# A change to a kernel

A Trainium2 kernel in raw Bass. Each change is traced through the code before it is run; then its result is given, and at the end why.

## The inputs

From the reference program:

~~~python
kernel_name = 'mk_seq_preln_d2_jaxref_r8_4c7b14'
~~~

The reference program's inputs, by name, type and shape:

~~~text
L0_attn_z: float32 [4, 1024, 128]
L0_attn_W_qkv: float32 [384, 128]
L0_ffn_w_gate: float32 [352, 128]
L0_ffn_w_up: float32 [352, 128]
L0_ffn_w_down: float32 [128, 352]
L1_attn_w_qkv: float32 [384, 128]
L1_attn_w_out: float32 [128, 128]
L1_attn_b_out: float32 [128]
L1_ffn_router_w: float32 [128, 8]
L1_ffn_w1: float32 [8, 128, 512]
L1_ffn_w2: float32 [8, 512, 128]
L1_ffn_bias: float32 [1, 1, 128]
~~~

## The kernel

This version passes the check below. Parts that the changes do not touch are left out, as marked.

~~~python
from contextlib import ExitStack
import numpy as np
import concourse.bass as bass
from concourse import mybir
F32 = mybir.dt.float32
BF16 = mybir.dt.bfloat16
I32 = mybir.dt.int32
U32 = mybir.dt.uint32
ALU = mybir.AluOpType
ACT = mybir.ActivationFunctionType
AX = mybir.AxisListType
B, N, D = 4, 1024, 128
H, DH = 16, 8
P = 128
TOK = B * N
T = TOK // P
TB = N // P
CH = 512
NCH = TOK // CH
TC = CH // P
HG = 4
G = B * H // HG
VH = DH + 1
VW = 32
# ... lines 25 to 27 left out
SCALE = float(DH) ** -0.5
I = 352
FC = [(0, 128), (128, 128), (256, 96)]
QB = 16
E = 8
F = 512
FE = F // P
CAP = TOK // E
SLOTS = 2 * E * CAP
ROW = D + 3
WHO = D + 2
# ... lines 39 to 45 left out
class Chain:
    def __init__(self, engine, sem):
        self.engine, self.sem, self.n = engine, sem, 0
    def inc(self, instruction):
        self.n += 1
        instruction.then_inc(self.sem, 1)
        return self.n
    def link(self, instruction):
        self.engine.wait_ge(self.sem, self.inc(instruction))
def bc(ap, n):
    return ap.unsqueeze(2).broadcast_to([ap.shape[0], ap.shape[1], n])
class Program:
    def __init__(self, nc, ctx):
        self.nc, self.ctx = nc, ctx
        self.X = ctx.enter_context(nc.sbuf_tensor("X", [P, T, D], F32))
# ... lines 61 to 68 left out
        self.taken = nc.dram_tensor("tokens_taken", [SLOTS, ROW], F32, kind="Internal").ap()
        self.made = [nc.dram_tensor(f"tokens_made{k}", [TOK, D], F32, kind="Internal").ap() for k in range(2)]
class FfnWeights:
    def __init__(self, p, c):
        nc = p.nc
        def sb(name, shape):
            return c.enter_context(nc.sbuf_tensor(name, shape, F32))
# ... lines 76 to 81 left out
        self.s_w = c.enter_context(nc.semaphore("ffn_weights_loaded"))
# ... lines 83 to 111 left out
        ch = self.steps
# ... lines 113 to 130 left out
def load_phase(p, x, fw, w_gate, w_up, w_down):
    nc = p.nc
    with ExitStack() as c:
        s_x = [c.enter_context(nc.semaphore(f"batch_loaded{b}")) for b in range(B)]
        s_c = c.enter_context(nc.semaphore("constants_made"))
# ... lines 136 to 178 left out
def project_phase(p, w_qkv, stacks, fw):
# ... lines 180 to 182 left out
    RING = 3
    STORES = 5
    with ExitStack() as c:
        def sb(name, shape, dt=F32):
            return c.enter_context(nc.sbuf_tensor(tag + name, shape, dt))
        def sem(name):
            return c.enter_context(nc.semaphore(name))
        mv, rstd = sb("mv", [P, T, 2]), sb("rstd", [P, T])
        xn, xt = sb("xn", [P, T, D]), sb("xt", [P, TOK])
        raw, w = sb("raw", [P, 3, D]), sb("w", [P, 3, D])
        rest = sb("rest", [P, RING, CH])
# ... lines 194 to 196 left out
        s_std, s_d = sem("std_taken"), sem("dve_steps")
# ... lines 198 to 200 left out
        s_w, s_wt, s_wk = sem("weights_loaded"), sem("weights_turned"), sem("weights_kept")
# ... lines 202 to 206 left out
        U = len(units)
# ... lines 208 to 215 left out
        def _(pe):
# ... lines 217 to 220 left out
            def bank(u):
                if u >= 2:
                    pe.wait_ge(s_tk, u - 1)
                return psT[u % 2]
# ... lines 225 to 343 left out
class Plain(Values):
    CLEARS = 6
    SETS = 3
    def __init__(self, p, c, values):
# ... lines 348 to 352 left out
        self.rest = [[c.enter_context(nc.sbuf_tensor(f"plain_rest{n}_{i}", [P, HG // 2, N], BF16))
# ... lines 354 to 391 left out
        for to, src in self.top_copies(g):
            sp.dma_start(to, src).then_inc(self.s_lt[g % self.SETS], 16)
    def load_rests(self, sp, g):
        for to, src in self.rest_copies(g):
# ... lines 396 to 425 left out
def softmax_phase(p, stacks, rotary, fw):
# ... lines 427 to 431 left out
    RING = 3
# ... lines 433 to 438 left out
        for half in range(HALVES):
# ... lines 440 to 450 left out
    with ExitStack() as c:
        def sb(name, shape, dt=F32):
            return c.enter_context(nc.sbuf_tensor(name, shape, dt))
        def sem(name):
            return c.enter_context(nc.semaphore(name))
# ... lines 456 to 461 left out
        rd, y = sb("rden", [P, TB * HG]), sb("quotients", [P, TB * HG, DH])
        psS = [c.enter_context(nc.psum_tensor(f"psS{i}", [P, CH], F32)) for i in range(RING)]
        psM = [c.enter_context(nc.psum_tensor(f"psM{i}", [P, 2, CH], F32)) for i in range(2)]
        psO = c.enter_context(nc.psum_tensor("psO", [P, CH], F32))
        s_sh = sem("shift_loaded")
        s_s, s_e = sem("scores_made"), sem("exps_done")
        s_av, s_ev = sem("halves_summed"), sem("sums_kept")
# ... lines 469 to 477 left out
        def _(pe):
# ... lines 479 to 501 left out
            def two_scores(g, half, i):
                cq, j = half // TB, half % TB
# ... lines 504 to 515 left out
            def av(g, half, part):
                n = g * HALVES + half
                cq, j = half // TB, half % TB
# ... lines 519 to 549 left out
            def earlier(g, half, part):
# ... lines 551 to 575 left out
        def _(act):
# ... lines 577 to 581 left out
            for g in range(G):
                for half in range(HALVES):
# ... lines 584 to 586 left out
                    for i, h in enumerate(HEADS):
                        u = n * HG + i
                        act.wait_ge(s_s, u + 1)
                        act.activation(pr[n % SLOTS_P][:, h, :], psS[u % RING][:, :], ACT.Exp,
                                       scale=SCALE).then_inc(s_e, 1)
# ... lines 592 to 597 left out
        def _(dve):
# ... lines 599 to 626 left out
            def merge(g):
                n = use["merge", g, 0]
                b, hg = g // HG, g % HG
                ps = psM[n % 2][:, :, :].rearrange("p e (x w) -> p (e x) w", w=VW)
# ... lines 631 to 637 left out
                xs = p.X[:, b * TB:(b + 1) * TB, hg * HG * DH:(hg + 1) * HG * DH]
                dve.tensor_tensor(xs, xs, y[:, :, :].rearrange("p (t h) d -> p t (h d)", t=TB), ALU.add).then_inc(s_mg, 1)
# ... lines 640 to 674 left out
WIDE = [(0, [[(0, 0)], [(1, 0), (3, CH - P)]]),
# ... lines 676 to 680 left out
NDEN = HG * TB
QUAD_ORDER = [("wide", 0), ("lone", 0), ("wide", 1), ("wide", 2), ("wide", 3), ("lone", 1)]
def causal_order():
    seq, d = [], 0
# ... lines 685 to 691 stand in the diff
    at, free = {}, 0
    for i, num in enumerate(NUMS):
        kind, n, h = num
        if kind == "wide" and h < HG - 1:
            continue
        free = max(free, seq.index(num) + 3)
# ... lines 698 to 702 left out
    ch.link(dve.tensor_reduce(amax, v, AX.X, ALU.max, apply_absolute_value=True))
# ... lines 704 to 715 left out
def paced(tasks, banks, kept, patient=()):
    left, done, order = list(tasks), {}, []
    names = {t[0] for t in left}
    vector, bank, now = 0.0, [0.0] * banks, 0.0
    while left:
        best = None
        for t in left:
            label, kind, cost, needs, first = t
            if any(x in names and x not in done for x in needs):
                continue
            ready = max([first] + [done[x] for x in needs if x in done])
            if kind == "slot":
                at = max(ready, min(bank))
                begin = max(vector, at + REACH)
            elif kind == "vector":
                at = begin = max(ready, vector)
            else:
                at = begin = ready
            key = begin - (URGENT if label[0] == "m" and ready <= vector else 0.0) + (PATIENT if label in patient else 0.0)
            if best is None or key < best[0]:
                best = (key, begin, at, t)
        _, begin, at, t = best
        label, kind, cost, needs, first = t
        while kept and kept[0] <= begin:
            kept.pop(0)
            if kind != "other":
                begin += 0.75 / UNIT
        end = begin + (cost / UNIT if kind != "pause" else cost)
        if kind in ("slot", "vector"):
            vector = end
        if kind == "slot":
            bank[bank.index(min(bank))] = end + 0.5
        done[label] = end
        if label[0] != "send":
            now = max(now, at)
        if label[0] == "d" and banks == 1:
            order.append((now, ("d_head",) + label[1:]))
            now += 1.0
        order.append((begin if label[0] == "send" else now, label))
        left.remove(t)
    return sorted(order, key=lambda x: x[0])
def middle_tasks(n, U):
    tasks = [(("norm", n, "f"), "vector", 3.8, [("s", n - 1, 1, 1), ("v", n - 1, 1)], 0.0)]
    for c in range(2):
        tasks.append((("apply", n, "f", c), "vector", 1.4, [("norm", n, "f")], 0.0))
        tasks.append((("round_x", n, c), "vector", 5.0, [("apply", n, "f", c)], 0.0))
        tasks.append((("x", n, c), "slot", 0.7, [("round_x", n, c)], 0.0))
    for t in range(TB):
        tasks.append((("g", n, t), "slot", 0.5, [("x", n, t // TC)], 0.0))
    tasks.append((("silu", n), "other", 6.0, [("g", n, t) for t in range(TB)], 0.0))
    for t in range(TB):
        tasks.append((("u", n, t), "slot", 0.5, [("silu", n)], 0.0))
        if t % 2:
            tasks.append((("round_h", n, t // 2), "vector", 7.0, [("u", n, t), ("u", n, t - 1)], 0.0))
    for c in range(2):
        for t in range(c * TC, (c + 1) * TC):
            tasks.append((("h", n, t), "slot", 0.55, [("round_h", n, t // 2), ("d", n, c - 1)], 0.0))
        tasks.append((("d", n, c), "slot", 0.7, [("h", n, t) for t in range(c * TC, (c + 1) * TC)], 0.0))
        tasks.append((("stats", n, c), "vector", 1.2, [("d", n, c)], 0.0))
    tasks.append((("norm", n, "p"), "vector", 3.8, [("stats", n, 0), ("stats", n, 1)], 0.0))
    for c in range(2):
        tasks.append((("apply", n, "p", c), "vector", 1.4, [("norm", n, "p")], 0.0))
        tasks.append((("px", n, c), "slot", 0.7, [("apply", n, "p", c)], 0.0))
    earlier = []
    for c in range(2):
        for k in range(2):
            tasks.append((("a", n, c, k), "slot", 2.5, [("px", n, c)] + earlier, 0.0))
            tasks.append((("s", n, c, k), "slot", 3.0, [("a", n, c, k)], 0.0))
            earlier = [("s", n, c, k)]
        tasks.append((("v", n, c), "slot", 0.7, [("px", n, c)], 0.0))
    last = [("s", n, c, k) for c in range(2) for k in range(2)] + [("v", n, c) for c in range(2)]
# ... lines 787 to 814 stand in the diff
                            send[:, b % 2, i, :], None, bounds_check=SLOTS - 1, oob_is_err=False).then_inc(s_sent[k][b % 2], 16)
def late_phase(p, fw, stacks, send, slots, experts, s_sent, rotary, w_qkv, w_out, b_out, router):
    nc = p.nc
    seq = causal_order()
    sums = causal_sums(seq)
    U = len(seq)
# ... lines 821 to 827 stand in the diff
    kept = sorted(g * U + u for g in range(G) for u in after)
    merge_at = max(after) - U + 2.0
    tasks, patient = [], set()
# ... lines 831 to 844 stand in the diff
        n0 = len(bank_of)
        for _, label in plan:
            if label[0] in SLOT_KINDS:
                k = len(bank_of)
# ... lines 849 to 851 left out
                earlier.append(max((x for x in range(k) if bank_of[x] == bank_of[k]), default=None))
    LEAD_SLOTS = sum(1 for _, x in plans[0] if x[0] in SLOT_KINDS)
    by_act, kept_at, counts = set(), {}, {"dve": 0, "act": 0}
    for label, k in use.items():
# ... lines 856 to 858 left out
        engine = "act" if act_keeps else "dve"
        counts[engine] += 1
        kept_at[label] = (engine, counts[engine])
    slot_label = list(use)
    lead_kept = {e: max(kept_at[x][1] for x in slot_label[:LEAD_SLOTS] if kept_at[x][0] == e) for e in ("act", "dve")}
    rows_at, units, hq_at = {}, [], {}
    for plan in plans:
        for _, label in plan:
            if label[0] == "round_x":
                rows_at["x", label[1], label[2]] = len(rows_at) + 1
            if label[0] == "apply" and label[2] != "f":
                rows_at["px" if label[2] == "p" else "rt", label[1], label[3]] = len(rows_at) + 1
            if label[0] in ("a", "s"):
                units.append(label)
# ... lines 873 to 878 stand in the diff
        def sem(name):
            return c.enter_context(nc.semaphore(name))
        values = sb("late_values", [P, 2 * HG, TB, HG * DH])
        pr = [sb(f"cprobs{i}", [P, HG, 2, CH]) for i in range(2)]
        ex = [sb(f"exps{i}", [P, 2, CH], BF16) for i in range(EX)]
        O = [sb(f"rotary_sums{i}", [P, N]) for i in range(2)]
        den = sb("den", [P, G * NDEN])
# ... lines 886 to 894 left out
        rest = area[:, 2 * CH:4 * CH].rearrange("p (b n) -> p b n", b=2)
        PART = PARTS * CH // 2
        part = [x.bitcast(BF16).rearrange("p (j n) -> p j n", j=PARTS) for x in (
            area[:, 4 * CH:4 * CH + PART], ht_area[:, 0:PART], ht_area[:, PART:2 * PART])]
        w = sb("l_w", [P, 5, D])
# ... lines 900 to 906 stand in the diff
        top, total = sb("r_top", [P, TB]), sb("r_total", [P, TB])
        lg, e = sb("r_logits", [P, TB, E]), sb("r_ex", [P, TB, E])
        best, which = sb("r_best", [P, TB, 8]), sb("r_which", [P, TB, 8], U32)
        whichf = sb("r_whichf", [P, 2, TB])
        hot, before = sb("r_hot", [P, 2, TB, E]), sb("r_before", [P, 2, TB, E])
        taken, pos, full = sb("r_taken", [P, 2, E]), sb("r_pos", [P, 2, TB]), sb("r_full", [P, 2, TB])
        psS = [c.enter_context(nc.psum_tensor(f"cpsS{i}", [P, 2, CH], F32)) for i in range(3)]
        psO = c.enter_context(nc.psum_tensor("cpsO", [P, CH], F32))
        psB = c.enter_context(nc.psum_tensor("cpsB", [P, CH], F32))
        banks = [psB[:, :]] + [psS[i][:, j, :] for i in range(3) for j in range(2)]
        raw = y[:, 0:4, :]
        s_f, s_kd, s_ka = sem("banks_filled"), sem("banks_kept_by_dve"), sem("banks_kept_by_act")
        s_d, s_rows, s_si, s_hq = sem("dve_steps"), sem("rows_ready"), sem("gates_made"), sem("hidden_quantised")
        s_y, s_p1, s_p2 = sem("quotients_ready"), sem("part1_made"), sem("part2_made")
        s_st = [sem(f"parts_stored{i}") for i in range(STORES)]
        s_vk, s_sub, s_ex = sem("values_kept"), sem("logits_shifted"), sem("choice_exps_done")
        s_hot, s_slot, s_c, s_who = sem("choices_made"), sem("slots_made"), sem("constants_made"), sem("token_numbers_made")
        s_w, s_tab, s_wt, s_wk = sem("weights_loaded"), sem("tables_loaded"), sem("weights_turned"), sem("weights_kept")
        s_s, s_e = sem("cscores_made"), sem("cexps_done")
        s_av, s_ev, s_oz = sem("chunks_summed"), sem("csums_kept"), sem("psO_cleared")
# ... lines 927 to 929 left out
        def bank(label):
            return banks[bank_of[use[label]]]
        def wait_kept(engine, label):
            by, count = kept_at[label]
# ... lines 934 to 939 stand in the diff
        def _(pe):
            begun = set()
            def part_of(g, cq, j, h, out):
                a = first_column(cq, j)
                kr, qr = stacks.stacks[3][g % 2], stacks.stacks[2][g % 2]
                diagonal = j >= TC * cq
                ins = pe.matmul(out, kr[:, h, j * P:(j + 1) * P], qr[:, h, cq * CH + a:(cq + 1) * CH],
# ... lines 947 to 951 left out
            def scores(g, u):
                n = g * U + u
                kind, x, y_ = seq[u]
                if n >= 3:
                    pe.wait_ge(s_e, n - 2)
# ... lines 957 to 962 left out
                elif kind == "wide":
                    cq, halves = WIDE[x]
# ... lines 965 to 973 left out
            def chunk_sum(g, kind, x, chunk):
                if kind == "wide":
                    cq, halves = WIDE[x]
                    parts = halves[chunk]
                    last = place[kind, x, HG - 1]
                else:
                    cq, parts, last = x, [(TC * x + 2, 0)], place[kind, x, 0]
                pe.wait_ge(s_e, g * U + last + 1)
                if (kind, x, chunk) == ("wide", 0, 0):
                    pe.wait_ge(stacks.s_v, g + 1)
                if chunk == 0 and kind == "wide" and x < 2 and (g or x):
                    pe.wait_ge(s_ev, g * 2 + x)
# ... lines 986 to 999 left out
            def fill(label):
# ... lines 1001 to 1005 left out
                if earlier[use[whole]] is not None and whole not in begun:
                    wait_kept(pe, slot_label[earlier[use[whole]]])
# ... lines 1008 to 1011 left out
                if kind in ("x", "px", "rt"):
                    pe.wait_ge(s_rows, rows_at[label])
# ... lines 1014 to 1028 left out
                elif kind in ("a", "s"):
                    cc, k = label[2:]
                    wait_kept(pe, ("px", n, cc))
                    ins = pe.matmul(to[:, :], w[:, k if kind == "a" else 3 + k, :], xt[:, cc * CH:(cc + 1) * CH],
                                    start=True, stop=True)
                elif kind == "v":
                    wait_kept(pe, ("px", n, label[2]))
                    for i in range(TC):
# ... lines 1037 to 1043 stand in the diff
                elif kind == "fy":
                    pe.wait_ge(s_y, 2 * n + label[2] + 1)
                    for i in range(TC):
                        ins = pe.transpose(to[:, i * P:(i + 1) * P], y[:, label[2] * TC + i, :], p.ident[:, :])
                elif kind == "fo":
                    wait_kept(pe, ("fy", n, label[2]))
                    for i in range(TC):
                        ins = pe.matmul(to[:, i * P:(i + 1) * P], yt[:, i * P:(i + 1) * P], wo[:, :], start=True, stop=True)
                elif kind == "l":
                    wait_kept(pe, ("rt", n, label[2]))
# ... lines 1054 to 1064 stand in the diff
            pe.wait_ge(fw.s_wq, 2)
            for j, (at, width) in enumerate(FC):
                ins = pe.transpose(banks[1][0:width, j * P:(j + 1) * P], fw.rawd[:, at:at + width], p.ident[:, :])
            ins.then_inc(s_wt, 1)
            for k in range(2):
                for j, (at, width) in enumerate(FC):
                    ins = pe.transpose(banks[2 + k][:, at:at + width], fw.raw[0:width, 3 * k + j, :], p.ident[0:width, 0:width])
                ins.then_inc(s_wt, 1)
            pe.wait_ge(s_w, 16 * 4)
            for t in range(4):
                ins = pe.transpose(banks[4][:, t * P:(t + 1) * P], raw[:, t, :], p.ident[:, :])
            ins.then_inc(s_wt, 1)
# ... lines 1077 to 1080 left out
            pe.wait_ge(s_kd, lead_kept["dve"])
# ... lines 1082 to 1097 left out
            pe.wait_ge(s_e, G * U)
# ... lines 1099 to 1101 left out
        def _(act):
            def keep_weights():
                act.wait_ge(s_wt, 1)
                act.activation(wd[:, 0:2, :], banks[1][:, 0:2 * P].rearrange("p (c d) -> p c d", c=2), ACT.Copy).then_inc(s_wk, 1)
                last = FC[2][1]
                act.activation(wd[0:last, 2, :], banks[1][0:last, 2 * P:3 * P], ACT.Copy).then_inc(s_wk, 1)
                for k in range(2):
                    act.wait_ge(s_wt, k + 2)
                    act.activation(wg[:, k, :], banks[2 + k][:, 0:I], ACT.Copy).then_inc(s_wk, 1)
                act.wait_ge(s_wt, 4)
# ... lines 1112 to 1120 left out
                act.activation(wo[:, :], banks[4][:, 3 * D:4 * D], ACT.Copy).then_inc(s_wk, 1)
            def work(label):
                kind, n = label[:2]
                if kind == "silu" and n:
# ... lines 1125 to 1132 stand in the diff
                        cc = label[2]
                        if kind == "px":
                            wait_read(act, ("u", n, cc * TC + TC - 1))
                        act.activation(xt[:, cc * CH:(cc + 1) * CH], bank(label), ACT.Copy).then_inc(s_ka, 1)
                    elif kind == "g":
                        act.activation(gate[:, label[2], :], bank(label)[:, 0:I], ACT.Silu).then_inc(s_ka, 1)
                    else:
                        t = label[2]
                        if t >= TC:
                            wait_read(act, ("d", n, t // TC - 1))
                        act.activation(ht[:, t % HTS, :, :], bank(label)[:, 0:3 * P].rearrange("p (c d) -> p c d", c=3),
                                       ACT.Copy).then_inc(s_ka, 1)
            def exps(g, u):
# ... lines 1146 to 1157 stand in the diff
                older, other = QUAD_ORDER[quad - 2], g if quad >= 2 else g - 1
                if y_ == 0 and other >= 0:
                    act.wait_ge(s_av, other * SUMS + done[older[0], older[1], 1 if older[0] == "wide" else 0])
                act.wait_ge(s_s, n + 1)
                if kind == "wide":
                    act.activation(pr[quad % 2][:, y_, :, :], psS[n % 3][:, :, :], ACT.Exp, scale=SCALE).then_inc(s_e, 1)
                else:
                    act.activation(pr[quad % 2][:, :, 0, 0:LONE],
                                   psS[n % 3][:, :, :].rearrange("p b (h n) -> p (b h) n", n=LONE), ACT.Exp,
                                   scale=SCALE).then_inc(s_e, 1)
# ... lines 1168 to 1171 left out
            for g in range(G):
                for u in range(U):
                    exps(g, u)
                    while todo and todo[0][0] <= g * U + u:
                        work(todo.pop(0)[1])
            for _, label in todo:
                work(label)
            for _, label in plans[2]:
                work(label)
        @block.vector
# ... lines 1182 to 1190 stand in the diff
                for i, t in enumerate(ts):
                    ch.inc(dve.bn_aggr(mv[:, i, :], p.stats[:, t, :]))
                dve.wait_ge(s_d, ch.n)
                ch.link(dve.tensor_scalar(ve[:, :], mv[:, :, 1], EPS, None, ALU.add))
                ch.link(dve.tensor_scalar(rstd[:, :].bitcast(I32), ve[:, :].bitcast(I32), -0.5, RSQRT_BITS, ALU.mult, ALU.add))
                ch.link(dve.tensor_scalar(ve[:, :], ve[:, :], -0.5, None, ALU.mult))
                for _ in range(3):
                    ch.link(dve.tensor_tensor(tmp[:, :], rstd[:, :], rstd[:, :], ALU.mult))
                    ch.link(dve.tensor_tensor(tmp[:, :], tmp[:, :], ve[:, :], ALU.mult))
                    ch.link(dve.scalar_tensor_tensor(rstd[:, :], tmp[:, :], 1.5, rstd[:, :], ALU.add, ALU.mult))
            def apply(n, kind, cc):
                mv, rstd = means[kind == "r"], stds[kind == "r"]
# ... lines 1203 to 1218 left out
                else:
                    ins.then_inc(s_rows, 1)
# ... lines 1221 to 1224 left out
            def round_rows(n, cc):
# ... lines 1226 to 1230 left out
                dve.tensor_tensor(rows, rows, bc(amax[:, 0:nb], QB), ALU.mult).then_inc(s_rows, 1)
                applied.append((n, "x", cc))
                rounded.append((s_rows, len(applied)))
            def round_hidden(n, i):
                after_last_round()
                dve.wait_ge(s_kd, max(kept_at["u", n, 2 * i][1], kept_at["u", n, 2 * i + 1][1]))
                rows = gate[:, 2 * i:2 * i + 2, :].rearrange("p t (n q) -> p (t n) q", q=QB)
                ch.link(round_fp4(dve, ch, rows, amax[:, :], rs[:, :], magic[:, :].rearrange("p (n q) -> p n q", q=QB)))
                dve.tensor_tensor(rows, rows, bc(amax[:, :], QB), ALU.mult).then_inc(s_hq, 1)
                rounded.append((s_hq, hq_at[n, i]))
            def add_rows(n, cc, label):
                xs = p.X[:, n * TB + cc * TC:n * TB + (cc + 1) * TC, :].rearrange("p t d -> p (t d)")
                dve.tensor_tensor(xs, xs, bank(label), ALU.add).then_inc(s_kd, 1)
# ... lines 1244 to 1246 left out
            def two_parts(u, src, release):
# ... lines 1248 to 1256 left out
                else:
                    ins.then_inc(s_kd, 1)
                    dve.wait_ge(s_kd, release)
                dve.tensor_copy(at[:, 1, :], rest[:, u % 2, :]).then_inc(s_p1, 1)
            def plain_unit(label):
# ... lines 1262 to 1264 left out
                ch.link(dve.tensor_tensor(rot[:, :], bank(label), tab[:, 0, at:at + CH], ALU.mult))
                two_parts(unit_at[label], bank(label), kept_at[label][1])
            def turned_unit(label):
                n, cc, k = label[1:]
                at = cc * CH
                dve.tensor_tensor(rot2[:, :], bank(label), tab[:, 1, at:at + CH], ALU.mult).then_inc(s_kd, 1)
                dve.wait_ge(s_kd, kept_at[label][1])
                ch.link(dve.tensor_tensor(rot[:, :], rot[:, :], rot2[:, :], ALU.add))
                two_parts(unit_at[label], rot[:, :], None)
# ... lines 1274 to 1290 stand in the diff
                dve.tensor_tensor(to, src, r, ALU.mult).then_inc(s_kd, 1)
# ... lines 1292 to 1349 stand in the diff
                    round_rows(n, label[2])
                elif kind == "round_h":
                    round_hidden(n, label[2])
                elif kind == "stats":
                    dve.wait_ge(s_kd, kept_at["d", n, label[2]][1])
# ... lines 1355 to 1371 stand in the diff
                        else:
                            wait_read(dve, ("v", n - 1, cc))
                            wait_read(dve, ("s", n - 1, cc, 1))
                        dve.tensor_copy(xt[:, cc * CH:(cc + 1) * CH], bank(label)).then_inc(s_kd, 1)
                    elif kind == "g":
# ... lines 1377 to 1379 left out
                        dve.tensor_copy(gate[:, cc, :], bank(label)[:, 0:I]).then_inc(s_kd, 1)
                    elif kind == "u":
# ... lines 1382 to 1385 left out
                        dve.tensor_tensor(gate[:, cc, :], gate[:, cc, :], bank(label)[:, 0:I], ALU.mult).then_inc(s_kd, 1)
                    elif kind == "h":
                        if cc >= TC:
                            wait_read(dve, ("d", n, 0))
                        dve.tensor_copy(ht[:, cc % HTS, :, :], bank(label)[:, 0:3 * P].rearrange("p (c d) -> p c d", c=3)
                                        ).then_inc(s_kd, 1)
# ... lines 1392 to 1397 left out
                    elif kind == "v":
# ... lines 1399 to 1401 left out
                        dve.tensor_copy(values[:, at:at + HG, cc * TC:(cc + 1) * TC, :].rearrange("p g t w -> p t g w"),
                                        bank(label).rearrange("p (t g w) -> p t g w", t=TC, g=HG)).then_inc(s_kd, 1)
                        if cc == 1:
                            dve.wait_ge(s_kd, kept_at[label][1])
                            dve.engine_nop().then_inc(s_vk, 1)
                    elif kind in ("fy", "rt"):
# ... lines 1408 to 1410 left out
                        dve.tensor_copy(to[:, :], bank(label)).then_inc(s_kd, 1)
                    else:
                        dve.tensor_copy(lg[:, cc * TC:(cc + 1) * TC, :].rearrange("p t e -> p (t e)"),
                                        bank(label)[:, 0:TC * E]).then_inc(s_kd, 1)
            def keep(g, cq):
                dve.wait_ge(s_av, g * SUMS + done["lone", cq, 0])
# ... lines 1417 to 1439 left out
        def _(pool):
# ... lines 1441 to 1455 left out
            pool.memset(send[:, :, :, WHO:ROW], 1.0e9).then_inc(s_zm, 1)
# ... lines 1457 to 1467 left out
            def work(label):
                kind, n = label[:2]
                if kind in ("a", "s"):
                    u = unit_at[label]
                    pool.wait_ge(s_p1, u + 1)
                    pool.tensor_tensor(part[u % STORES][:, 2, :], rest[:, u % 2, :], part[u % STORES][:, 1, :],
                                       ALU.subtract).then_inc(s_p2, 1)
# ... lines 1475 to 1478 left out
                elif kind == "send":
                    k, i = label[2:]
                    if k == 0 and i == 0:
                        if n >= 2:
                            for kk in range(2):
                                pool.wait_ge(s_sent[kk][n % 2], 16 * TB * (n // 2))
# ... lines 1485 to 1491 stand in the diff
            pool.wait_ge(s_zs, 128)
            todo = list(plans[1])
            for g in range(G):
                for u in range(U):
                    if u == FILL_AT and (g + 1) % HG and g:
                        fill_values(g + 1)
                    while todo and todo[0][0] <= g * U + u:
# ... lines 1499 to 1504 left out
        def _(sp):
            sp.dma_start(raw[:, 0:3, :], w_qkv.rearrange("(t p) d -> p t d", p=P)).then_inc(s_w, 16)
            sp.dma_start(raw[:, 3, :], w_out).then_inc(s_w, 16)
            sp.dma_start(bias[:, :], b_out.unsqueeze(0).broadcast_to([P, D])).then_inc(s_w, 16)
            sp.dma_start(rw[:, :], router).then_inc(s_w, 16)
# ... lines 1510 to 1512 left out
            def work(label):
# ... lines 1514 to 1521 left out
                elif kind == "load":
# ... lines 1523 to 1527 left out
                    else:
                        sp.wait_ge(s_s, (n * HG - 1) * U)
# ... lines 1530 to 1550 left out
        self.half = E // 2
# ... lines 1552 to 1565 left out
def expert_phase(p, send, slots, experts, s_sent, bias, out):
# ... lines 1567 to 1570 left out
    with ExitStack() as c:
        def sb(name, shape, dt=F32):
            return c.enter_context(nc.sbuf_tensor(name, shape, dt))
        def sem(name):
            return c.enter_context(nc.semaphore(name))
# ... lines 1576 to 1605 left out
        def _(sp):
# ... lines 1607 to 1624 left out
            for k in range(2):
                all_scattered(k)
                mv = p.made[k].rearrange("(t p) d -> p t d", p=P)
# ... lines 1628 to 1683 left out
        def _(dve):
# ... lines 1685 to 1696 left out
            def add(k, b):
                dve.wait_ge(s_bk[b], 16 * (k + 1))
                dve.wait_ge(s_x, 1 + k * B)
                xs = p.X[:, b * TB:(b + 1) * TB, :]
# ... lines 1701 to 1714 left out
def build(nc, ins, outs):
    (z, w_qkv0, w_gate, w_up, w_down, w_qkv1, w_out, b_out, router, w1, w2, bias, cos, sin) = ins
    with ExitStack() as ctx:
        p = Program(nc, ctx)
        s_sent = [[ctx.enter_context(nc.semaphore(f"choice{k}_sent{i}")) for i in range(2)] for k in range(2)]
        with ExitStack() as c0:
# ... lines 1721 to 1728 left out
            send = c0.enter_context(nc.sbuf_tensor("sent_rows", [P, 2, TB, ROW], F32))
            slots = c0.enter_context(nc.sbuf_tensor("slots", [P, 2, T], U32))
# ... lines 1731 to 1750 left out
    ins = [nc.dram_tensor(n, a.shape, mybir.dt.from_np(a.dtype), kind="ExternalInput").ap() for n, a in arrays.items()]
# ... lines 1752 to 1755 left out
~~~

## The check

Each version is built for the chip and then run in the instruction-level simulator with its race detector on. The run must end, and the outputs must be finite and agree with the reference within bounds. A version can fail by a data race, a semaphore race, a deadlock, NaN or inf, wrong values, a read of memory that it has not written, or a refusal by the build. The simulator fills memory that was never written with NaN and refuses most reads of bytes that still belong to an earlier tile. The race detector takes semaphore waits and drains, with what follows from them, as order. Queue order serves between TensorE's matmuls and transposes, except in the row-tile case below; on another engine it does not order a compute instruction's write after an earlier compute instruction's read, whatever the distance. It also counts as data races, when nothing orders them, two engines on one PSUM bank and 32-partition quadrant, reads included; two matmuls from different row tiles of one tiling mode into one bank and quadrant; and two Pool instructions in which different Q7 cores both read or both write the same 16 partitions, the cores being counted from each operand's start partition. A wait on an engine's compute instruction covers its earlier compute instructions. Most reads of SBUF or PSUM bytes last written under another tensor's name are refused, padding included.

## Change 1, to the kernel above

~~~diff
--- before.py
+++ after.py
@@ -685,7 +685,7 @@
     for i, num in enumerate(NUMS):
         seq.append(num)
         upto = (i + 1) * NDEN // len(NUMS)
-        seq += [("den", x // TB, x % TB) for x in range(d, upto)]
+        seq += [("den", x % HG, x // HG) for x in range(d, upto)]
         d = upto
     return seq
 def causal_sums(seq):
@@ -787,28 +787,36 @@
     first = (n * HG - 1) * U + 1.0 if n else 0.0
     tasks.append((("load", n), "other", 0.5, last, first))
     return tasks
-def merge_tasks(g, first):
-    return [(("m", g, half), "slot", 0.9, [("m", g, half - 1), ("fy", g // HG - 1, half)], first) for half in range(2)]
+def merge_tasks(g, first, halves=(0, 1)):
+    return [(("m", g, half), "slot", 0.9, [("m", g, half - 1), ("fy", g // HG - 1, half)], first) for half in halves]
+def bias_task(n):
+    return [(("bias", n), "vector", 1.3, [("apply", n, "p", 0), ("apply", n, "p", 1)], 0.0)]
 def choice_tasks(b, first):
     tasks = []
     for c in range(2):
         tasks.append((("fy", b, c), "slot", 0.7, [("m", b * HG + HG - 1, c), ("fo", b, c - 1)], first))
-        tasks.append((("fo", b, c), "slot", 0.7, [("fy", b, c)], first))
-        tasks.append((("stats_out", b, c), "vector", 1.8, [("fo", b, c)], first))
-    tasks.append((("norm", b, "r"), "vector", 3.8, [("stats_out", b, 0), ("stats_out", b, 1), ("ps", b - 1)], first))
-    for c in range(2):
-        tasks.append((("apply", b, "r", c), "vector", 1.4, [("norm", b, "r")], first))
-    for c in range(2):
-        tasks.append((("rt", b, c), "slot", 0.7, [("apply", b, "r", c), ("l", b, c - 1)], first))
-        tasks.append((("l", b, c), "slot", 0.2, [("rt", b, c)], first))
-    tasks.append((("top", b), "vector", 0.5, [("l", b, 0), ("l", b, 1)], first))
-    tasks.append((("choice_exp", b), "other", 2.5, [("top", b)], first))
-    tasks.append((("choose", b), "vector", 8.0, [("choice_exp", b)], first))
-    tasks.append((("ps", b), "slot", 3.0, [("choose", b)], first))
-    earlier = [("ps", b)]
-    for k, i in [(k, i) for k in range(2 if b < B - 1 else 1) for i in range(TB)]:
-        tasks.append((("send", b, k, i), "other", 3.0 if b < B - 1 else 0.2, earlier, first))
-        earlier = [("send", b, k, i)]
+        tasks.append((("fo", b, c), "slot", 0.7, [("fy", b, c), ("bias", b)], first))
+        tasks.append((("stats_out", b, c), "vector", 1.2, [("fo", b, c)], first))
+    share = 1.0 if b < B - 1 else 0.6
+    earlier = ("ps", b - 1)
+    for cs in [(0, 1)] if b < B - 1 else [(0,), (1,)]:
+        of = (b,) if b < B - 1 else (b,) + cs
+        norm = ("norm", b, "r") + of[1:]
+        tasks.append((norm, "vector", 3.8 * share, [("stats_out", b, c) for c in cs] + [earlier], first))
+        for c in cs:
+            tasks.append((("apply", b, "r", c), "vector", 1.4, [norm], first))
+        for c in cs:
+            tasks.append((("rt", b, c), "slot", 0.7, [("apply", b, "r", c), ("l", b, c - 1)], first))
+            tasks.append((("l", b, c), "slot", 0.2, [("rt", b, c)], first))
+        tasks.append((("top",) + of, "vector", 0.5, [("l", b, c) for c in cs], first))
+        tasks.append((("choice_exp",) + of, "other", 2.5, [("top",) + of], first))
+        tasks.append((("choose",) + of, "vector", 8.0 * share, [("choice_exp",) + of], first))
+        earlier = ("ps",) + of
+        tasks.append((earlier, "slot", 3.0, [("choose",) + of], first))
+        last = earlier
+        for k, i in [(k, i) for k in range(2 if b < B - 1 else 1) for c in cs for i in range(c * TC, (c + 1) * TC)]:
+            tasks.append((("send", b, k, i), "other", 3.0 if b < B - 1 else 0.2, [last], first))
+            last = ("send", b, k, i)
     return tasks
 def send_row(p, pool, send, slots, b, k, i, s_sent):
     pool.indirect_dma_start(p.taken[:, :], bass.IndirectOffsetOnAxis(ap=slots[:, k, b * TB + i:b * TB + i + 1], axis=0),
@@ -821,7 +829,7 @@
     place = {s: i for i, s in enumerate(seq)}
     done = {x: i + 1 for i, (_, x) in enumerate(sorted(sums.items()))}
     SUMS = len(done)
-    made = [place["den", d // TB, d % TB] for d in range(NDEN)]
+    made = [place["den", d % HG, d // HG] for d in range(NDEN)]
     EX, STORES, HTS = 2, 3, TC
     LOAD, v, s_ld = stacks.LOAD, stacks.v, stacks.s_ld
     after = {max(u for u, x in sums.items() if x == ("lone", cq, 0)) + 1: cq for cq in range(2)}
@@ -831,14 +839,21 @@
     for b in range(B):
         if b:
             tasks += middle_tasks(b, U)
+        tasks += bias_task(b)
         for g in range(b * HG, min((b + 1) * HG, G - 1)):
             tasks += merge_tasks(g, (g + 1) * U + merge_at)
         if b < B - 1:
             choice = choice_tasks(b, (b + 1) * HG * U + merge_at)
             tasks += choice
             patient |= {t[0] for t in choice if t[0][0] not in ("fy", "fo")}
-    plans = [paced(middle_tasks(0, U), 7, []), paced(tasks, 1, kept, patient)]
-    plans.append(paced(merge_tasks(G - 1, 0.0) + choice_tasks(B - 1, 0.0), 7, []))
+    first_half = (G - 1) * U + 2.0 + max(place["den", HG - 1, TC - 1], *[u for u, cq in after.items() if cq == 0])
+    last = merge_tasks(G - 1, first_half, (0,)) + choice_tasks(B - 1, first_half)
+    early = [t for t in last if (t[0][3] < TC if t[0][0] == "send" else t[0][-1] == 0)]
+    body = paced(tasks + early, 1, kept, patient)
+    plans = [paced(middle_tasks(0, U), 7, []), [x for x in body if x[0] < G * U - 4.0]]
+    given = {x for _, x in plans[1]}
+    rest = [t for t in tasks + last + merge_tasks(G - 1, 0.0, (1,)) if t[0] not in given]
+    plans.append(paced([t[:4] + (0.0,) for t in rest], 7, []))
     SLOT_KINDS = ("x", "g", "u", "h", "d", "px", "a", "s", "v", "m", "fy", "fo", "rt", "l", "ps")
     use, bank_of, earlier = {}, [], []
     for i, plan in enumerate(plans):
@@ -873,6 +888,7 @@
             if label[0] == "round_h":
                 hq_at[label[1:]] = len(hq_at) + 1
     unit_at = {x: i for i, x in enumerate(units)}
+    choice_at = {x: i + 1 for i, x in enumerate([label[1:] for plan in plans for _, label in plan if label[0] == "choose"])}
     with ExitStack() as c:
         def sb(name, shape, dt=F32):
             return c.enter_context(nc.sbuf_tensor(name, shape, dt))
@@ -900,7 +916,7 @@
         y, yt, rt = sb("l_y", [P, TB, D]), sb("l_yt", [P, CH]), sb("l_rt", [P, CH])
         wo, bias, rw = sb("l_wo", [P, D]), sb("l_bias", [P, D]), sb("l_router", [P, E])
         means, stds = [sb(f"l_mv{i}", [P, TB, 2]) for i in range(2)], [sb(f"l_rstd{i}", [P, TB]) for i in range(2)]
-        ve, tmp = sb("l_ve", [P, TB]), sb("l_tmp", [P, TB])
+        l_ve, l_tmp = sb("l_ve", [P, TB]), sb("l_tmp", [P, TB])
         rd = sb("l_rden", [P, NDEN])
         tri, ones = sb("r_tri", [P, P]), sb("r_ones", [P, P])
         ids_i, ids = sb("r_ids_i", [P, E], I32), sb("r_ids", [P, E])
@@ -934,6 +950,8 @@
             engine.wait_ge(s_ka if by == "act" else s_kd, count)
         def wait_read(engine, label):
             engine.wait_ge(s_f, use[label] + 1)
+        def tiles_in(label):
+            return slice(label[2] * TC, (label[2] + 1) * TC) if label[2:] else slice(0, TB)
         def tiles_of(n, c):
             return range(n * TB + c * TC, n * TB + (c + 1) * TC)
         @block.tensor
@@ -1037,7 +1055,7 @@
                         t = label[2] * TC + i
                         ins = pe.matmul(to[:, i * P:(i + 1) * P], xt[:, t * P:(t + 1) * P], w[:, 2, :], start=True, stop=True)
                 elif kind == "m":
-                    pe.wait_ge(s_ev, 2 * (n + 1))
+                    pe.wait_ge(s_ev, 2 * n + label[2] + 1)
                     for i in range(TC):
                         t = label[2] * TC + i
                         ins = pe.transpose(to[:, i * P:(i + 1) * P], O[n % 2][:, t * P:(t + 1) * P], p.ident[:, :])
@@ -1054,11 +1072,12 @@
                     for i in range(TC):
                         ins = pe.matmul(to[:, i * E:(i + 1) * E], rt[:, i * P:(i + 1) * P], rw[:, :], start=True, stop=True)
                 else:
-                    pe.wait_ge(s_hot, n + 1)
+                    pe.wait_ge(s_hot, choice_at[label[1:]])
                     pe.wait_ge(s_c, 5)
-                    flat = 2 * TB * E
-                    pe.matmul(to[:, 0:flat], tri[:, :], hot[:, :, :, :].rearrange("p k t e -> p (k t e)"), start=True, stop=False)
-                    ins = pe.matmul(to[:, 0:flat], ones[:, :], before[:, :, :, :].rearrange("p k t e -> p (k t e)"),
+                    tiles = tiles_in(label)
+                    out = to[:, 0:2 * (tiles.stop - tiles.start) * E].rearrange("p (k x) -> p k x", k=2)
+                    pe.matmul(out, tri[:, :], hot[:, :, tiles, :].rearrange("p k t e -> p k (t e)"), start=True, stop=False)
+                    ins = pe.matmul(out, ones[:, :], before[:, :, tiles, :].rearrange("p k t e -> p k (t e)"),
                                     start=False, stop=True)
                 ins.then_inc(s_f, 1)
             pe.wait_ge(s_oz, 1 + len(banks))
@@ -1125,8 +1144,9 @@
                     wait_kept(act, ("g", n, TB - 1))
                     act.activation(gate[:, :, :], gate[:, :, :], ACT.Silu).then_inc(s_si, 1)
                 elif kind == "choice_exp":
-                    act.wait_ge(s_sub, n + 1)
-                    act.activation(e[:, :, :], e[:, :, :], ACT.Exp).then_inc(s_ex, 1)
+                    act.wait_ge(s_sub, choice_at[label[1:]])
+                    mine = e[:, tiles_in(label), :]
+                    act.activation(mine, mine, ACT.Exp).then_inc(s_ex, 1)
                 elif label in by_act:
                     act.wait_ge(s_f, use[label] + 1)
                     if kind in ("x", "px"):
@@ -1146,12 +1166,12 @@
                 kind, x, y_ = seq[u]
                 n = g * U + u
                 if kind == "den":
-                    d = x * TB + y_
+                    d = y_ * HG + x
                     if g * NDEN + d >= EX:
                         act.wait_ge(s_e, made[(d - EX) % NDEN] + (g if d >= EX else g - 1) * U + 1)
                     act.wait_ge(s_s, n + 1)
-                    at = g * NDEN + y_ * HG + x
-                    act.activation(ex[y_ % EX][:, :, :], psS[n % 3][:, :, :], ACT.Exp, scale=SCALE,
+                    at = g * NDEN + d
+                    act.activation(ex[d % EX][:, :, :], psS[n % 3][:, :, :], ACT.Exp, scale=SCALE,
                                    accum_out=den[:, at:at + 1]).then_inc(s_e, 1)
                     return
                 quad = QUAD_ORDER.index((kind, x))
@@ -1182,9 +1202,10 @@
         def _(dve):
             ch = Chain(dve, s_d)
             applied, rounded = [], []
-            def norm(n, kind):
-                ts = range(n * TB, (n + 1) * TB)
-                mv, rstd = means[kind == "r"], stds[kind == "r"]
+            def norm(n, kind, tiles=slice(0, TB)):
+                ts = range(n * TB, (n + 1) * TB)[tiles]
+                mv, rstd = means[kind == "r"][:, tiles, :], stds[kind == "r"][:, tiles]
+                ve, tmp = l_ve[:, tiles], l_tmp[:, tiles]
                 if applied:
                     dve.wait_ge(s_rows, len(applied))
                 dve.wait_ge(s_d, ch.n)
@@ -1274,17 +1295,17 @@
             def merge(label):
                 g, half = label[1:]
                 b, hg = g // HG, g % HG
-                if half == 0:
-                    dve.wait_ge(s_e, (g + 1) * U)
-                    if g:
-                        dve.wait_ge(s_kd, kept_at["m", g - 1, 1][1])
-                    else:
-                        dve.wait_ge(s_wt, 4)
-                    ch.link(dve.reciprocal(rd[:, :], den[:, g * NDEN:(g + 1) * NDEN]))
+                dve.wait_ge(s_e, g * U + place["den", HG - 1, (half + 1) * TC - 1] + 1)
+                if g:
+                    dve.wait_ge(s_kd, kept_at["m", g - 1, half][1])
+                elif half == 0:
+                    dve.wait_ge(s_wt, 4)
+                mine = slice(half * TC * HG, (half + 1) * TC * HG)
+                ch.link(dve.reciprocal(rd[:, mine], den[:, g * NDEN + mine.start:g * NDEN + mine.stop]))
                 if b and hg == 0:
                     wait_read(dve, ("fy", b - 1, half))
                 dve.wait_ge(s_f, use[label] + 1)
-                r = rd[:, half * TC * HG:(half + 1) * TC * HG].rearrange("p (t h) -> p t h", h=HG).unsqueeze(3).broadcast_to(
+                r = rd[:, mine].rearrange("p (t h) -> p t h", h=HG).unsqueeze(3).broadcast_to(
                     [P, TC, HG, DH])
                 src = bank(label).rearrange("p (t h w) -> p t h w", t=TC, w=VW)[:, :, :, 0:DH]
                 to = y[:, half * TC:(half + 1) * TC, hg * HG * DH:(hg + 1) * HG * DH].rearrange("p t (h d) -> p t h d", d=DH)
@@ -1292,58 +1313,66 @@
                 if hg == HG - 1:
                     dve.wait_ge(s_kd, kept_at[label][1])
                     dve.engine_nop().then_inc(s_y, 1)
+            def add_bias(b):
+                dve.wait_ge(s_w, 16 * 4)
+                dve.wait_ge(s_rows, len(applied))
+                xs = p.X[:, b * TB:(b + 1) * TB, :]
+                ch.link(dve.tensor_tensor(xs, xs, bias[:, :].unsqueeze(1).broadcast_to([P, TB, D]), ALU.add))
             def stats_out(b, cc):
                 dve.wait_ge(s_kd, kept_at["fo", b, cc][1])
-                dve.wait_ge(s_w, 16 * 4)
-                xs = p.X[:, b * TB + cc * TC:b * TB + (cc + 1) * TC, :]
-                ch.link(dve.tensor_tensor(xs, xs, bias[:, :].unsqueeze(1).broadcast_to([P, TC, D]), ALU.add))
                 stats_of(b, cc)
-            def shift_logits(b):
-                dve.wait_ge(s_kd, kept_at["l", b, 1][1])
-                ch.link(dve.tensor_reduce(top[:, :], lg[:, :, :], AX.X, ALU.max))
-                dve.tensor_tensor(e[:, :, :], lg[:, :, :], bc(top[:, :], E), ALU.subtract).then_inc(s_sub, 1)
-            def choose(b):
-                dve.wait_ge(s_ex, b + 1)
-                ch.link(dve.tensor_reduce(total[:, :], e[:, :, :], AX.X, ALU.add))
-                ch.link(dve.reciprocal(total[:, :], total[:, :]))
-                ch.link(dve.tensor_tensor(e[:, :, :], e[:, :, :], bc(total[:, :], E), ALU.mult))
-                for t in range(TB):
+            def shift_logits(label):
+                b, tiles = label[1], tiles_in(label)
+                dve.wait_ge(s_kd, kept_at["l", b, (label[2:] or (1,))[0]][1])
+                ch.link(dve.tensor_reduce(top[:, tiles], lg[:, tiles, :], AX.X, ALU.max))
+                dve.tensor_tensor(e[:, tiles, :], lg[:, tiles, :], bc(top[:, tiles], E), ALU.subtract).then_inc(s_sub, 1)
+            def choose(label):
+                b, tiles = label[1], tiles_in(label)
+                lo, hi = tiles.start, tiles.stop
+                dve.wait_ge(s_ex, choice_at[label[1:]])
+                ch.link(dve.tensor_reduce(total[:, tiles], e[:, tiles, :], AX.X, ALU.add))
+                ch.link(dve.reciprocal(total[:, tiles], total[:, tiles]))
+                ch.link(dve.tensor_tensor(e[:, tiles, :], e[:, tiles, :], bc(total[:, tiles], E), ALU.mult))
+                for t in range(lo, hi):
                     ch.inc(dve.max(best[:, t, :], e[:, t, :]))
                 dve.wait_ge(s_d, ch.n)
-                for t in range(TB):
+                for t in range(lo, hi):
                     ch.inc(dve.max_index(which[:, t, :], best[:, t, :], e[:, t, :]))
                 dve.wait_ge(s_d, ch.n)
-                ch.inc(dve.tensor_copy(send[:, b % 2, :, D:WHO], best[:, :, 0:2]))
-                ch.link(dve.tensor_copy(whichf[:, :, :], which[:, :, 0:2].rearrange("p t k -> p k t")))
+                ch.inc(dve.tensor_copy(send[:, b % 2, tiles, D:WHO], best[:, tiles, 0:2]))
+                ch.link(dve.tensor_copy(whichf[:, :, tiles], which[:, tiles, 0:2].rearrange("p t k -> p k t")))
                 dve.wait_ge(s_c, 5)
                 for k in range(2):
-                    ch.inc(dve.tensor_tensor(hot[:, k, :, :], ids[:, :].unsqueeze(1).broadcast_to([P, TB, E]),
-                                             bc(whichf[:, k, :], E), ALU.is_equal))
+                    ch.inc(dve.tensor_tensor(hot[:, k, tiles, :], ids[:, :].unsqueeze(1).broadcast_to([P, hi - lo, E]),
+                                             bc(whichf[:, k, tiles], E), ALU.is_equal))
                 if b == 0:
                     ch.link(dve.memset(before[:, :, 0, :], 0.0))
+                elif lo == 0:
+                    ch.link(dve.tensor_copy(before[:, :, 0, :], taken[:, :, :]))
                 else:
-                    ch.link(dve.tensor_copy(before[:, :, 0, :], taken[:, :, :]))
-                for t in range(1, TB + 1):
+                    dve.wait_ge(s_d, ch.n)
+                for t in range(lo + 1, hi + 1):
                     to = before[:, :, t, :] if t < TB else taken[:, :, :]
                     ch.link(dve.tensor_tensor(to, before[:, :, t - 1, :], hot[:, :, t - 1, :], ALU.add))
                 dve.engine_nop().then_inc(s_hot, 1)
             def make_slots(label):
-                b = label[1]
+                b, tiles = label[1], tiles_in(label)
+                width = (tiles.stop - tiles.start) * E
                 dve.wait_ge(s_f, use[label] + 1)
-                flat = hot[:, :, :, :].rearrange("p k t e -> p (k t e)")
-                dve.tensor_tensor(flat, bank(label)[:, 0:2 * TB * E], flat, ALU.mult).then_inc(s_kd, 1)
+                mine = hot[:, :, tiles, :].rearrange("p k t e -> p k (t e)")
+                dve.tensor_tensor(mine, bank(label)[:, 0:2 * width].rearrange("p (k x) -> p k x", k=2), mine, ALU.mult).then_inc(s_kd, 1)
                 dve.wait_ge(s_kd, kept_at[label][1])
-                ch.link(dve.tensor_reduce(pos[:, :, :], hot[:, :, :, :], AX.X, ALU.add))
-                ch.inc(dve.tensor_scalar(full[:, :, :], pos[:, :, :], float(CAP), float(4 * SLOTS), ALU.is_ge, ALU.mult))
-                ch.inc(dve.tensor_scalar(whichf[:, 0, :], whichf[:, 0, :], float(CAP), None, ALU.mult))
-                ch.link(dve.tensor_scalar(whichf[:, 1, :], whichf[:, 1, :], float(CAP), float(E * CAP), ALU.mult, ALU.add))
-                ch.link(dve.tensor_tensor(pos[:, :, :], pos[:, :, :], full[:, :, :], ALU.add))
-                ch.link(dve.tensor_tensor(pos[:, :, :], pos[:, :, :], whichf[:, :, :], ALU.add))
-                dve.tensor_copy(slots[:, :, b * TB:(b + 1) * TB], pos[:, :, :]).then_inc(s_slot, 1)
+                ch.link(dve.tensor_reduce(pos[:, :, tiles], hot[:, :, tiles, :], AX.X, ALU.add))
+                ch.inc(dve.tensor_scalar(full[:, :, tiles], pos[:, :, tiles], float(CAP), float(4 * SLOTS), ALU.is_ge, ALU.mult))
+                ch.inc(dve.tensor_scalar(whichf[:, 0, tiles], whichf[:, 0, tiles], float(CAP), None, ALU.mult))
+                ch.link(dve.tensor_scalar(whichf[:, 1, tiles], whichf[:, 1, tiles], float(CAP), float(E * CAP), ALU.mult, ALU.add))
+                ch.link(dve.tensor_tensor(pos[:, :, tiles], pos[:, :, tiles], full[:, :, tiles], ALU.add))
+                ch.link(dve.tensor_tensor(pos[:, :, tiles], pos[:, :, tiles], whichf[:, :, tiles], ALU.add))
+                dve.tensor_copy(slots[:, :, b * TB + tiles.start:b * TB + tiles.stop], pos[:, :, tiles]).then_inc(s_slot, 1)
             def work(label):
                 kind, n = label[:2]
                 if kind == "norm":
-                    norm(n, label[2])
+                    norm(n, label[2], *[slice(cc * TC, (cc + 1) * TC) for cc in label[3:]])
                 elif kind == "apply":
                     apply(n, label[2], label[3])
                 elif kind == "round_x":
@@ -1355,17 +1384,19 @@
                     stats_of(n, label[2])
                 elif kind == "stats_out":
                     stats_out(n, label[2])
+                elif kind == "bias":
+                    add_bias(n)
                 elif kind == "top":
-                    shift_logits(n)
+                    shift_logits(label)
                 elif kind == "choose":
-                    choose(n)
+                    choose(label)
                 elif kind == "m":
                     merge(label)
                 elif kind == "ps":
                     make_slots(label)
                 elif kind in SLOT_KINDS and label not in by_act:
                     dve.wait_ge(s_f, use[label] + 1)
-                    cc = label[2]
+                    cc = label[2] if label[2:] else None
                     if kind in ("x", "px"):
                         if kind == "px":
                             wait_read(dve, ("u", n, cc * TC + TC - 1))
@@ -1485,7 +1516,8 @@
                         pool.iota(send[:, n % 2, :, WHO].bitcast(I32), pattern=[[P, TB]], base=n * N,
                                   channel_multiplier=1).then_inc(s_who, 1)
                         pool.wait_ge(s_who, n + 1)
-                        pool.wait_ge(s_slot, n + 1)
+                    if k == 0 and i % TC == 0 and (n, i // TC) in choice_at or (n,) in choice_at and k == 0 and i == 0:
+                        pool.wait_ge(s_slot, choice_at.get((n,), choice_at.get((n, i // TC))))
                     send_row(p, pool, send, slots, n, k, i, s_sent)
             for _, label in plans[0]:
                 work(label)
~~~

### Trace

**1. The diff, hunk by hunk.**
- `causal_order`: dens go tile-major, `("den", x % HG, x // HG)`.
- Tasks: `merge_tasks` takes `halves`; new `bias_task`; `choice_tasks` splits batch 3 into labels `(b, c)`.
- `made`: re-indexed.
- Plans: batch 3's first half enters the body, which is cut at `G * U - 4.0`; leftovers form `plans[2]`.
- `choice_at`: counts for `s_hot`, `s_sub`, `s_ex`, `s_slot`.
- `ve`/`tmp` become `l_ve`/`l_tmp`, sliced; new `tiles_in`.
- PE: "m" waits `s_ev` at `2 * n + label[2] + 1`; "ps" takes tile slices.
- ACT: sliced `choice_exp`; den uses `d = y_ * HG + x`.
- DVE: `norm`, `merge` (`rd`, `s_e`), `shift_logits`, `choose`, `make_slots` sliced; new `add_bias`.
- Pool: `s_slot` wait moved.

**2. Den order.** For d=0, 1, 4, 31 the labels are (0,0), (1,0), (0,1), (3,7). ACT recomputes d as 0, 1, 4, 31, and `at = g * NDEN + d` equals the old `y_ * HG + x`, so the columns of `den` do not move. `ex[d % EX]` alternates; d=2 waits `made[0] + g*U + 1`, and d=0 of g=1 waits `made[30] + 0*U + 1`, each the previous user of that buffer. These waits name an earlier ACT instruction and match its position.

**3. Does merge half 0 read `den` columns not yet written?** It reads d=0..15 of the group and waits `s_e >= g*U + place["den", 3, 3] + 1`; (3,3) is d=15. Dens are placed in rising d and `s_e` rises once per u, so all sixteen are complete. Half 1 waits for (3,7), d=31, the final entry of `seq`, hence `(g+1)*U`. Both are sufficient.

**4. `rd` and `y` reuse.** The reciprocal rewrites only `rd[:, mine]`. Its last reader is the product of ("m", g-1, half), whose count `kept_at["m", g - 1, half][1]` is awaited on `s_kd`. For g=0 there is no earlier reader. The `s_wt` wait remains for half 0 only: `raw = y[:, 0:4, :]`, and half 1 writes tiles 4..7, outside `raw`. `wait_read(dve, ("fy", b - 1, half))` still guards `y` between batches.

**5. PE's lower `s_ev` threshold.** "m"(n,0) reads `O[n % 2]` columns 0..511 and waits 2n+1. Is that first increment the one for cq 0? `chunk_sum` of wide 1 waits `g * 2 + 1`, so one keep per cq, cq 0 first. Key blocks 0, 1, 3 (wide 0) and 2 (lone 0) make the whole of cq 0. n=15: half 0 waits 31, half 1 waits 32. The body of `keep` is left out; its later write is for the other cq, and the printed lines give nothing against disjoint halves.

**6. The plan cut.** `early` selects the last label field equal to 0, or send tile below 4. Every batch-3 choice label except the sends ends in c, including ("norm",3,"r",0) and ("ps",3,0). `given` removes what `plans[1]` holds; `rest` holds the remainder plus ("m",15,1), and a need absent from `names` counts as met. The non-send times are monotone, so the cut is a prefix of the schedule. Could a send fall in plan 1 while its "ps" falls in plan 2? Then Pool waits late on `s_slot`, while PE, ACT and DVE go on to make it. "d_head" and "d" straddle the cut only if a middle phase ends at the very tail; batch 3's middle must precede group 12.

**7. Can the early half deadlock?** m(15,0) has `first_half = 15U + 2 + max(place d15, after cq 0)`. At that position PE has issued scores past d15, ACT has exps that depend only on earlier sums, and DVE's keep stands ten positions before. The waits point backwards. norm(3,"r",0) needs ("ps",2); fo(3,0) needs ("bias",3), which needs apply p of batch 3. No cycle appears. PE's `wait_ge(s_e, G * U)` protects the psS banks, reused as general banks, before plan 2.

**8. Counts.** `choice_at` = {(0,):1, (1,):2, (2,):3, (3,0):4, (3,1):5}, because each norm needs the preceding "ps". `s_sub`, `s_ex`, `s_hot` and `s_slot` rise once per choice in that order. Pool: n=0 at i=0 waits 1; n=2 waits 3; n=3 at i=0 waits 4, at i=4 waits 5. `get((3,), ...)` falls through to the half. The precedence of `and`/`or` gives just these cases.

**9. Split choose.** Half 0: lo=0, hi=4; copies `taken` to `before[0]` and writes `before[1..4]`. PE's ps(3,0) reads tiles 0..3. Half 1: lo=4, hi=8; no copy, waits `s_d` for hot, writes `before[5..7]`, then `taken`. Does it read `before[4]` after `make_slots(3,0)` has altered hot? `before[4]` was summed and linked in choose(3,0), earlier than that multiply. ps(3,1) reads 4..7. Half 1's DVE writes touch none of half 0's tiles, so PE and DMA reads of half 0 do not meet them.

**10. Shapes.** ps half: `to[:, 0:64]` viewed [P,2,32]; hot slice [P,2,4,8] becomes [P,2,32], (t e) contiguous. Both matmuls use the same output, start then accumulate; the Trainium skill on PSUM has the first clear the bits and the second add. Full batch: [P,2,64] as before in bytes. `make_slots` reads one PSUM input, legal for VectorE. `hi - lo` = 4 matches `bc(whichf[:, k, tiles], E)`.

**11. `norm` slices.** `range(24, 32)[slice(4, 8)]` gives 28..31; `mv` is sliced, so `mv[:, i, :]` with i=0..3 lands on tiles 4..7. Before writing, `s_rows` at `len(applied)` covers apply's reads of `mv` and `rstd`. Uses of the old names `ve`/`tmp` in omitted lines cannot be seen.

**12. `add_bias`.** X is rewritten in place. Earlier readers are apply p, covered by `dve.wait_ge(s_rows, len(applied))`; the bias load by `s_w` at 64. `ch.link` completes it before any later DVE add, and fo needs ("bias", b). "stats" for p came before apply p, so pre-bias statistics are intact. The sum changes only by float order: (x + bias) + fo. `stats_out` then waits for fo's `s_kd`; its dropped `s_w` wait moved to `add_bias`.

**13. Sends.** Iota at (3,0,0) writes column WHO for all eight tiles after batch 1's 128 increments; DVE fills D:WHO per half. The `s_slot` wait on a later DVE instruction covers apply and choose. Slots columns 24..27 and 28..31 are separate. In-flight DMAs on tiles 0..3 do not meet writes on 4..7.

**14. Weighing.** No fault follows from the printed lines. The riskiest new access is half 0's read of `den` and `O` before the group ends, closed by the `s_e` wait on `place["den", HG - 1, (half + 1) * TC - 1] + 1` and `s_ev` at 2n+1. What remains uncertain is the omitted keep and apply code and the cut's schedule. The forecast is a pass.

Verdict before the run: it passes the check (chance of passing: 86 in 100).

### Result

The version passed the check. It also gave the right result on a Trainium2 chip.

## Why change 1 passed

A near version failed with a data race:

~~~text
RaceCondition: Single-core race (core 0)
WRITE(sent_rows) without proper synchronization with prior op READ(sent_rows) that updates choice0_sent1 to 144, but this WRITE only waited on choice0_sent1 >= 128. The prior op is SDMA packets on SWDGE queue 0 (qPoolDynamic) engines 0,1,2,3,4,5,6,7,8,9,10,11,12,13,14,15 (#56 on engine 0).
Prior Instruction I-22356 :  PL DMACopy out=[dt.float32@tokens_taken_set:[[131, 8192], [1, 131]]] in=[dt.float32@sent_rows_set+1572:[[2096, 128], [1, 131]], dt.uint32@slots_set+28:[[64, 128], [1, 1]], R[Pool_val_8191_22354]] queue=qPoolDynamic mode=Copy oob_is_err=False cce_op=AluOpType.bypass single_packet=False ant_dge_precooked=False  update:S[choice0_sent1]+=16
[cut]
~~~

From that version to this one:

~~~diff
--- before.py
+++ after.py
@@ -849,5 +849,6 @@
     first_half = (G - 1) * U + 2.0 + max(place["den", HG - 1, TC - 1], *[u for u, cq in after.items() if cq == 0])
     last = merge_tasks(G - 1, first_half, (0,)) + choice_tasks(B - 1, first_half)
-    body = paced(tasks + [t for t in last if "send" in t[0] or ("norm", B - 1, "r", 1) not in t[3] and t[0][-1] == 0], 1, kept, patient)
+    early = [t for t in last if (t[0][3] < TC if t[0][0] == "send" else t[0][-1] == 0)]
+    body = paced(tasks + early, 1, kept, patient)
     plans = [paced(middle_tasks(0, U), 7, []), [x for x in body if x[0] < G * U - 4.0]]
     given = {x for _, x in plans[1]}
~~~

The place that could most easily break is the order of batch 3's sends on Pool. Only the label with `k == 0 and i == 0` waits on `s_sent` and runs the iota, which writes column `WHO` of all eight tiles. So ("send", 3, 0, 0) must come before every other send of batch 3.

`paced` tests only needs found in `names`. The line `early = [t for t in last if (t[0][3] < TC ...` keeps tiles 4 to 7 out of the body. In `rest` they stand with ("ps", 3, 1), which follows ("ps", 3, 0) through the second norm, so they sort after tile 0.

The near version admitted every send. ("ps", 3, 1) was absent there, so ("send", 3, 0, 4) counted as ready at `first_half`, ahead of tile 0. The message fits: the read starts at 1572 = (8 + 4) * 131 in `sent_rows` and at 28 = 3 * 8 + 4 in `slots`, and its increment is the ninth on `choice0_sent1`, 144 after batch 1's 128. The unnamed write that waited only for 128 is likely the iota, which follows that wait. The deciding rule, that an absent need counts as met, comes from the code; that the write had waited only for 128, with nothing to order it after the DMA that brings 144, comes from the message.

The trace in hindsight. Step 6 came nearest: it stated that "a need absent from `names` counts as met" but did not apply this to the second-half sends. Step 13 checked the iota against batch 1's increments and not against ("send", 3, 0, 4) of its own batch, so the closest risk stayed open; step 14 named the reads of `den` and `O` instead. Steps 5, 7, 11 and 12 rest partly on left-out lines of `keep`, `apply` and the plan loops; "batch 3's middle must precede group 12" in step 6 was not traced. The pass settles the doubts about `keep`, `apply` and the cut for the checker, and the chip run gave the right result.

To carry over. When a task list is split between plans and the scheduler treats absent needs as met, check each kept task whose need was left out, above all where one task of a series carries the wait and the write for all of them.
